# A change to a kernel

A Trainium2 kernel in raw Bass. Each change is traced through the code before it is run; then its result is given, and at the end why.

## The inputs

The reference program's inputs, by name, type and shape:

~~~text
x: float32 [8, 512, 256]
ctx_512: float32 [8, 1601, 128]
L0_attn_Wq: float32 [256, 16, 64]
L0_attn_Wkv_down: float32 [256, 64]
L0_attn_Wk_up: float32 [64, 16, 64]
L0_attn_Wv_up: float32 [64, 16, 64]
L0_attn_Wout: float32 [16, 64, 256]
L0_xattn_Wk: float32 [256, 256]
L0_xattn_bk: float32 [256]
L0_xattn_Wq: float32 [256, 256]
L0_xattn_bq: float32 [256]
L0_xattn_Wv: float32 [256, 256]
L0_xattn_bv: float32 [256]
L0_xattn_Wck: float32 [128, 256]
L0_xattn_bck: float32 [256]
L0_xattn_Wcq: float32 [256, 256]
L0_xattn_bcq: float32 [256]
L0_xattn_Wcv: float32 [128, 256]
L0_xattn_bcv: float32 [256]
L0_xattn_Wp: float32 [256, 256]
L0_xattn_bp: float32 [256]
L0_ffn_router_w: float32 [8, 256]
L0_ffn_router_b: float32 [8]
L0_ffn_experts_inter: float32 [7, 256, 1024]
L0_ffn_experts_out: float32 [7, 1024, 256]
~~~

## The kernel

This version passes the check below. Parts that the changes do not touch are left out, as marked.

~~~python
from contextlib import ExitStack
import concourse.bass as bass
from concourse import mybir
F32 = mybir.dt.float32
F32R = mybir.dt.float32r
BF16 = mybir.dt.bfloat16
I32 = mybir.dt.int32
U32 = mybir.dt.uint32
ALU = mybir.AluOpType
ACT = mybir.ActivationFunctionType
AX = mybir.AxisListType
P = 128
B, S, D = 8, 512, 256
DC = D // P
TT = S // P
H0, HD, LD = 16, 64, 64
PAIRS = H0 // 2
H1, HW = 16, 16
QUADS = H1 // 4
SC, CW = 1601, 128
SCP = SC + 1
CT = -(-SC // P)
LAST = SC - (CT - 1) * P
CH = TT + CT
# ... lines 25 to 27 left out
SLOTS = NX * CAP
# ... lines 29 to 35 left out
class Resources:
    def __init__(self, nc, ctx):
        self.nc, self.ctx = nc, ctx
    def sb(self, name, shape, dt):
        return self.ctx.enter_context(self.nc.sbuf_tensor(name, shape, dt))
    def ps(self, name, shape, dt=F32):
        return self.ctx.enter_context(self.nc.psum_tensor(name, shape, dt))
    def sem(self, name):
        return self.ctx.enter_context(self.nc.semaphore(name))
class Chain:
    def __init__(self, engine, sem, first, passed=None):
        self.engine, self.sem, self.first, self.n, self.passed = engine, sem, first, 0, passed
# ... lines 48 to 53 left out
def at_least(engine, sem, value):
    if not isinstance(value, int) or value > 0:
        engine.wait_ge(sem, value)
def wait_apart(engine, passed, sem, value):
    engine.wait_ge(sem, value)
    engine.sem_inc(passed, 1)
# ... lines 60 to 75 left out
        last = nc.vector.bn_stats(w["stats"][:, t, :], x[:, t, :])
    link(last, apart=True)
    for t in range(TT):
        last = nc.vector.bn_aggr(w["mv"][:, t, :], w["stats"][:, t, :])
# ... lines 80 to 92 left out
        last = nc.vector.tensor_scalar(xn[:, t, :], x[:, t, :], w["mv"][:, t, 0:1], w["rstd"][:, t:t + 1],
                                       ALU.subtract, ALU.mult)
# ... lines 95 to 116 left out
def prepare(nc, g, i):
    with ExitStack() as ctx:
# ... lines 119 to 162 left out
        def _(pool):
            nc.gpsimd.memset(g["ident"][:, :], 0.0).then_inc(id_set, 1)
            nc.gpsimd.memset(g["identb"][:, :], 0.0).then_inc(id_set, 1)
            nc.gpsimd.memset(g["mask_t"][:, :], 0.0).then_inc(id_set, 1)
            nc.gpsimd.memset(g["mask_n"][:, :], 0.0).then_inc(id_set, 1)
            nc.gpsimd.memset(g["before"][:, :], 1.0).then_inc(id_set, 1)
            pool.wait_ge(id_set, 5)
            for m in ("ident", "identb"):
                nc.gpsimd.affine_select(out=g[m][:, :], in_=g[m][:, :], compare_op=ALU.not_equal, fill=1.0, base=0,
                                        pattern=[[-1, P]], channel_multiplier=1).then_inc(const_set, 1)
            nc.gpsimd.affine_select(out=g["mask_t"][:, :], in_=g["mask_t"][:, :], compare_op=ALU.is_ge, fill=MASKED,
                                    base=0, pattern=[[1, P]], channel_multiplier=-1).then_inc(const_set, 1)
            nc.gpsimd.affine_select(out=g["mask_n"][:, :], in_=g["mask_n"][:, :], compare_op=ALU.is_ge, fill=MASKED,
                                    base=0, pattern=[[-1, P]], channel_multiplier=1).then_inc(const_set, 1)
            nc.gpsimd.affine_select(out=g["before"][:, :], in_=g["before"][:, :], compare_op=ALU.is_gt, fill=0.0,
                                    base=0, pattern=[[1, P]], channel_multiplier=-1).then_inc(const_set, 1)
            nc.gpsimd.iota(g["tok"][:, :], pattern=[[P, TT]], base=0, channel_multiplier=1).then_inc(const_set, 1)
            nc.gpsimd.iota(g["slot0"][:, :, :], pattern=[[0, TT], [CAP, NE]], base=-FAR, channel_multiplier=0).then_inc(const_set, 1)
            nc.gpsimd.iota(g["prio"][:, :, :], pattern=[[0, TT], [-1, NE]], base=NE, channel_multiplier=0).then_inc(const_set, 1)
            nc.gpsimd.iota(none_tok[:, :, :], pattern=[[1, SLOTS // P], [0, 1]], base=B * S,
                           channel_multiplier=SLOTS // P).then_inc(const_set, 1)
# ... lines 184 to 235 left out
                    last = nc.tensor.transpose(pB[:, n, q * LD:(q + 1) * LD], w[:, q * P:(q + 1) * P], g["ident"][0:LD, 0:LD])
# ... lines 237 to 239 left out
                last = nc.tensor.transpose(pB[:, 2, c * NE:(c + 1) * NE], rw[:, c * P:(c + 1) * P], g["ident"][0:NE, 0:NE])
# ... lines 241 to 256 left out
def latent_stage(nc, g, i):
    with ExitStack() as ctx:
# ... lines 259 to 261 left out
        K = 2
# ... lines 263 to 268 left out
        ll = r.sb("a_ll", [LD, S], F32R)
        v = r.sb("a_v", [P, TT, LD], F32)
        pT = r.ps("a_pT", [P, DC, S])
        pL = r.ps("a_pL", [P, S])
        pV = r.ps("a_pV", [P, TT, LD])
# ... lines 274 to 277 left out
        lat_out, passed = r.sem("a_lat_out"), r.sem("a_passed")
# ... lines 279 to 282 left out
        NORM_AT, TURN_AT = (0, 2, 4), PAIRS - 2
        @block.sync
        def _(sp):
# ... lines 286 to 290 left out
            def batch(b, k, follow):
                wait_apart(sp, passed, low, b * JOBS + 1)
                wait_apart(sp, passed, v_ready, b + 1)
# ... lines 294 to 296 left out
                for half in range(2):
                    wait_apart(sp, passed, low, b * JOBS + 1 + (half + 1) * HALF)
                    mine = slice(half * HALF, (half + 1) * HALF)
                    for src, dst in ((qh, g["q0h"]), (ql, g["q0l"])):
                        sp.dma_start(dst[bass.ds(b * PAIRS + half * HALF, HALF)].rearrange("q p n -> p q n"),
                                     src[:, mine, :].bitcast(F32)).then_inc(q_out[half], 16)
                    if half == 0 and follow >= 2:
                        wait_apart(sp, passed, xn_ready, b + 2)
# ... lines 305 to 311 left out
        def _(dve):
            def norm_part(b, chain, part):
                if part == 0:
                    dve.wait_ge(x_in, b * 16 + 16)
                    norm_stats(nc, chain, x, w)
                elif part == 1:
# ... lines 318 to 325 left out
            chain = Chain(dve, chain_s, 0, passed)
            for part in range(3):
                norm_part(0, chain, part)
            split_x(0, 0)
            def batch(b, k, follow):
                chain = Chain(dve, chain_s, (b + 1) * LN_LINKS, passed)
                at_least(dve, lat_out, b * 48)
                dve.wait_ge(high, b * JOBS + 1)
                nc.vector.tensor_tensor(ll[:, :], pL[0:LD, :], lh[0:LD, :].bitcast(F32), ALU.subtract).then_inc(low, 1)
                for q in range(PAIRS):
                    if q in NORM_AT and follow:
                        norm_part(b + 1, chain, NORM_AT.index(q))
                    if q == TURN_AT and follow:
# ... lines 339 to 345 left out
        def _(act):
            def turned(b, k):
                act.wait_ge(tr_done, b + 1)
                for d in range(DC):
                    nc.scalar.activation(xh[k][:, d, :], pT[:, d, :], ACT.Copy).then_inc(x_high, 1)
            turned(0, 0)
            def batch(b, k, follow):
                at_least(act, lat_out, b * 48)
                act.wait_ge(lat_done, b + 1)
                nc.scalar.activation(lh[:, :], pL[:, :], ACT.Copy).then_inc(high, 1)
                act.wait_ge(v_done, b + 1)
                nc.scalar.activation(v[:, :, :], pV[:, :, :], ACT.Copy).then_inc(v_ready, 1)
                for q in range(PAIRS):
                    if q == TURN_AT and follow:
                        turned(b + 1, 1 - k)
# ... lines 361 to 363 left out
                    nc.scalar.activation(qh[:, q, :], pQ[:, q % 4, :], ACT.Copy).then_inc(high, 1)
            slotted_steps(act, B, K, batch)
        @block.tensor
        def _(pe):
            def turn(b):
                pe.wait_ge(xn_ready, b + 1)
                at_least(pe, x_low, b * DC)
                transpose_tokens(nc, xn, g["ident"], pT).then_inc(tr_done, 1)
            turn(0)
            def batch(b, k, follow):
                pe.wait_ge(x_low, b * DC + DC)
                at_least(pe, low, b * JOBS - JOBS + 1)
                for d in range(DC):
                    last = three_passes(nc, pL[:, :], (g["ddh"][:, d, :, :], g["ddl"][:, d, :, :]), (xh[k][:, d, :], xl[k][:, d, :]),
                                        d == 0, d == DC - 1)
                last.then_inc(lat_done, 1)
                at_least(pe, v_ready, b)
                for t in range(TT):
                    for d in range(DC):
                        toks = slice(t * P, (t + 1) * P)
                        last = three_passes(nc, pV[:, t, :], (xh[k][:, d, toks], xl[k][:, d, toks]),
                                            (g["ddh"][:, d, 0, :], g["ddl"][:, d, 0, :]), d == 0, d == DC - 1)
                last.then_inc(v_done, 1)
                for q in range(PAIRS):
                    if q == TURN_AT and follow:
                        turn(b + 1)
                    at_least(pe, low, b * JOBS + q - 2 if q >= 4 else b * JOBS + q - 3)
                    for d in range(DC):
                        cols = slice(q * P, (q + 1) * P)
                        last = three_passes(nc, pQ[:, q % 4, :], (g["wth"][:, d, cols], g["wtl"][:, d, cols]),
                                            (xh[k][:, d, :], xl[k][:, d, :]), d == 0, d == DC - 1)
                    last.then_inc(q_done, 1)
            slotted_steps(pe, B, K, batch)
def latent_attention(nc, g):
    with ExitStack() as ctx:
        r = Resources(nc, ctx)
        K = 4
        q1 = [r.sb(f"b_q1_{k}", [P, 2, S], F32R) for k in range(K)]
        R = 96
        q2 = [r.sb(f"b_q2_{k}", [R + 1, 2, S], F32R) for k in range(K)]
        k1 = [r.sb(f"b_k1_{k}", [P, S], F32R) for k in range(K)]
        k2 = [r.sb(f"b_k2_{k}", [R + 1, S], F32R) for k in range(K)]
        v = [r.sb(f"b_v_{k}", [P, TT, LD], F32) for k in range(K)]
# ... lines 407 to 427 stand in the diff
            slotted_steps(engine, STEPS, K, body)
        @block.sync
        def _(sp):
            def load(it, k):
                for src, dst in ((g["q0h"], q1[k][0:LD]), (g["q0l"], q1[k][LD:P]), (g["q0h"], q2[k][0:LD])):
                    sp.dma_start(dst.bitcast(F32), src[it].rearrange("(a d) n -> d a n", a=2)).then_inc(loaded[k], 16)
# ... lines 434 to 534 stand in the diff
                    pe.wait_ge(row_in[k], (it // K) * 16 + 16)
                at_least(pe, exp_done, it * TT + j - 1)
# ... lines 537 to 575 stand in the diff
        z = r.sb("c_z", [P, PAIRS, S], F32)
        x = r.sb("c_x", [P, TT, D], F32)
        xn = r.sb("c_xn", [P, TT, D], F32)
        xnT = r.sb("c_xnT", [P, DC, S], F32)
        c = r.sb("c_ctx", [P, CT, CW], F32)
        cT = r.sb("c_ctxT", [P, SC], F32)
        w = ln_work(r, "c")
        sh = r.sb("c_sh", [P, 3, DC, S], F32R)
        sl = r.sb("c_sl", [P, 3, DC, S], F32R)
        ch = r.sb("c_ch", [P, DC, SCP], F32R)
        cl = r.sb("c_cl", [P, DC, SCP], F32R)
        vx = r.sb("c_vx", [P, CH, H1, 2 * HW], F32)
        pO = r.ps("c_pO", [P, TT, D])
        pT = r.ps("c_pT", [P, DC, S])
        pJ = r.ps("c_pJ", [P, 4, 512])
        z_in, x_in, c_in, chain_s, ones_set = (r.sem(n) for n in ("c_z_in", "c_x_in", "c_c_in", "c_chain", "c_ones_set"))
        o_done, xn_ready, tr_done, xnT_ready = (r.sem(n) for n in ("c_o_done", "c_xn_ready", "c_tr_done", "c_xnT_ready"))
        job_done, high, low, vals, ctr = (r.sem(n) for n in ("c_job_done", "c_high", "c_low", "c_vals", "c_ctr"))
        keys_out, cvals_out, vals_out, passed = (r.sem(n) for n in ("c_keys_out", "c_cvals_out", "c_vals_out", "c_passed"))
        splits_out = [r.sem(f"c_splits_out_{t}") for t in range(3)]
        block = ctx.enter_context(nc.Block())
        jobs = [("ctx", n) for n in range(-(-CT // 4))]
        jobs += [("key", m, n) for m in range(DC) for n in range(4)]
        jobs += [("cval", n) for n in range(-(-CT // 2))]
        jobs += [("split", t, m) for t in range(3) for m in range(DC)]
        jobs += [("val", n) for n in range(TT // 2)]
        NJ = len(jobs)
        OUTPUT_AT, NORM_AT, TURN_AT = 0, (0, 1, 8, 13), 17
        kinds = {"ctx": ("ctx",), "split": ("key", "split"), "value": ("cval", "val")}
        def count(kind, upto):
            return sum(1 for q in jobs[:upto] if q[0] in kinds[kind])
        NCTX, NSPL, NVAL = (count(n, NJ) for n in ("ctx", "split", "value"))
        NCOL = [(0, 400), (400, 400), (800, 400), (1200, 401)]
        NKEY, NCV = sum(q[0] == "key" for q in jobs), sum(q[0] == "cval" for q in jobs)
        def freed(engine, b, n):
            kind = jobs[n][0]
            if kind == "ctx":
                engine.wait_ge(ctr, b * NCTX + count("ctx", n + 1))
            elif kind in ("key", "split"):
# ... lines 615 to 618 left out
        def _(sp):
# ... lines 620 to 622 left out
            def load_z(b):
                sp.dma_start(z[:, :, :], g["z0"][bass.ds(b * PAIRS, PAIRS)].rearrange("q p n -> p q n")).then_inc(z_in, 16)
            def load_x(b):
                sp.dma_start(x[:, :, :], i["x"][b].rearrange("(t p) d -> p t d", p=P)).then_inc(x_in, 16)
            def batch(b, follow):
                if follow:
                    wait_apart(sp, passed, ctr, b * NCTX + NCTX)
                    load_context(b + 1)
                    wait_apart(sp, passed, o_done, b + 1)
                    load_z(b + 1)
                    wait_apart(sp, passed, xn_ready, b + 1)
                    load_x(b + 1)
                wait_apart(sp, passed, low, b * NSPL + NKEY)
                for src, dst in ((ch, g["c1h"]), (cl, g["c1l"])):
                    view = dst[bass.ds(b * QUADS, QUADS)].rearrange("(m a) r n -> (a r) m n", a=2)
                    sp.dma_start(view[:, :, 0:SC], src[:, :, 0:SC].bitcast(F32)).then_inc(keys_out, 16)
                    sp.dma_start(view[:, :, SC:SCP], src[:, :, SC - 1:SC].bitcast(F32), allow_slow_non_contiguous=True).then_inc(keys_out, 16)
                wait_apart(sp, passed, vals, b * NVAL + NCV)
                sp.wait_ge(ones_set, 1)
# ... lines 642 to 645 left out
                for t in range(3):
                    wait_apart(sp, passed, low, b * NSPL + NKEY + (t + 1) * DC)
                    for src, dst in ((sh, g["s1h"]), (sl, g["s1l"])):
                        sp.dma_start(dst[t, bass.ds(b * QUADS, QUADS)].rearrange("(m a) r n -> (a r) m n", a=2),
                                     src[:, t, :, :].bitcast(F32)).then_inc(splits_out[t], 16)
                wait_apart(sp, passed, vals, b * NVAL + NVAL)
# ... lines 652 to 666 left out
        def _(pool):
            nc.gpsimd.memset(vx[:, :, :, HW:2 * HW], 1.0).then_inc(ones_set, 1)
        @block.scalar
        def _(act):
            def batch(b):
                for n, job in enumerate(jobs):
                    if job[0] == "ctx":
                        if n == 0:
                            at_least(act, job_done, b * NJ)
                        at_least(act, job_done, b * NJ + n + 1)
                        lo, hi = job[1] * 512, min(SC, job[1] * 512 + 512)
                        nc.scalar.activation(cT[:, lo:hi], pJ[:, n % 4, 0:hi - lo], ACT.Copy).then_inc(ctr, 1)
                    if n == TURN_AT:
                        at_least(act, tr_done, b + 1)
                        for d in range(DC):
                            nc.scalar.activation(xnT[:, d, :], pT[:, d, :], ACT.Copy).then_inc(xnT_ready, 1)
                    if job[0] in ("key", "split"):
                        if job == ("key", 0, 0):
                            at_least(act, keys_out, b * 64)
                        if job[0] == "split" and job[2] == 0:
                            at_least(act, splits_out[job[1]], b * 32)
                        at_least(act, job_done, b * NJ + n + 1)
                        if job[0] == "key":
                            lo, wd = NCOL[job[2]]
                            dst, src, bias = ch[:, job[1], lo:lo + wd], pJ[:, n % 4, 0:wd], g["bias_col"][:, 3, job[1]:job[1] + 1]
                        else:
                            dst, src, bias = sh[:, job[1], job[2], :], pJ[:, n % 4, :], g["bias_col"][:, job[1], job[2]:job[2] + 1]
                        nc.scalar.activation(dst, src, ACT.Identity, bias=bias).then_inc(high, 1)
            batches(act, batch)
        @block.vector
        def _(dve):
            dve.wait_ge(ones_set, 1)
            def batch(b):
                chain = Chain(dve, chain_s, b * (LN_LINKS + 1), passed)
                def norm_part(part):
                    if part == 0:
# ... lines 703 to 705 left out
                        chain.link(nc.vector.tensor_tensor(x[:, :, :].rearrange("p t d -> p (t d)"), x[:, :, :].rearrange("p t d -> p (t d)"),
                                                           pO[:, :, :].rearrange("p t d -> p (t d)"), ALU.add))
                        nc.vector.tensor_tensor(res.rearrange("p (t d) -> p t d", t=TT), x[:, :, :],
                                                g["bias_row"][:, 2, :].unsqueeze(1).broadcast_to([P, TT, D]), ALU.add)
                    elif part == 1:
                        norm_stats(nc, chain, x, w)
                    elif part == 2:
# ... lines 713 to 716 left out
                for n, job in enumerate(jobs):
                    if n in NORM_AT:
                        norm_part(NORM_AT.index(n))
                    if job[0] in ("key", "split"):
                        at_least(dve, high, b * NSPL + count("split", n + 1))
                        if job[0] == "key":
                            lo, wd = NCOL[job[2]]
                            dst, hi_, src, bias = (cl[:, job[1], lo:lo + wd], ch[:, job[1], lo:lo + wd], pJ[:, n % 4, 0:wd],
                                                   g["bias_col"][:, 3, job[1]:job[1] + 1])
                        else:
                            dst, hi_, src, bias = (sl[:, job[1], job[2], :], sh[:, job[1], job[2], :], pJ[:, n % 4, :],
                                                   g["bias_col"][:, job[1], job[2]:job[2] + 1])
                        nc.vector.scalar_tensor_tensor(out=dst, in0=src, scalar=bias, in1=hi_.bitcast(F32),
                                                       op0=ALU.add, op1=ALU.subtract).then_inc(low, 1)
                    if job[0] in ("cval", "val"):
                        if job[1] == 0:
                            done, each = (cvals_out, 32) if job[0] == "cval" else (vals_out, 16)
                            at_least(dve, done, b * each * QUADS)
                        at_least(dve, job_done, b * NJ + n + 1)
                        for a in range(2):
                            tile = 2 * job[1] + a
                            if job[0] == "cval" and tile >= CT:
                                continue
                            rows = LAST if job[0] == "cval" and tile == CT - 1 else P
                            at, row = (tile + TT, 1) if job[0] == "cval" else (tile, 0)
# ... lines 742 to 747 left out
        def _(pe):
            def batch(b):
                for n, job in enumerate(jobs):
# ... lines 751 to 756 left out
                    slot = pJ[:, n % 4, :]
                    if job[0] == "ctx":
# ... lines 759 to 762 left out
                                last = nc.tensor.transpose(slot[:, q * P:q * P + rows], c[0:rows, t, :], g["ident"][0:rows, 0:rows])
                        last.then_inc(job_done, 1)
# ... lines 765 to 772 left out
                    if job[0] == "key":
                        at_least(pe, ctr, b * NCTX + NCTX)
                        lo, wd = NCOL[job[2]]
                        nc.tensor.matmul(slot[:, 0:wd], g["xWck"][:, job[1] * P:(job[1] + 1) * P], cT[:, lo:lo + wd],
                                         start=True, stop=True).then_inc(job_done, 1)
                    if job[0] == "cval":
# ... lines 779 to 784 left out
                        last.then_inc(job_done, 1)
                    if n == TURN_AT:
                        at_least(pe, xn_ready, b + 1)
                        at_least(pe, xnT_ready, b * DC)
                        transpose_tokens(nc, xn, g["ident"], pT).then_inc(tr_done, 1)
                    if job == ("split", 0, 0):
                        at_least(pe, xnT_ready, b * DC + DC)
                    if job[0] == "split":
# ... lines 793 to 796 left out
                        last.then_inc(job_done, 1)
                    if job[0] == "val":
# ... lines 799 to 803 left out
                        last.then_inc(job_done, 1)
            batches(pe, batch)
def mixed_attention(nc, g):
    with ExitStack() as ctx:
        r = Resources(nc, ctx)
        K = 2
        R = 96
# ... lines 811 to 815 left out
        part = [r.sb(f"d_part_{k}", [P, 4 * TT, 4], F32) for k in range(K)]
        negm = [r.sb(f"d_negm_{k}", [P, 8 * TT], F32) for k in range(K)]
        mT = [r.sb(f"d_mT_{k}", [4 * TT, 2, P], F32R) for k in range(K)]
        z = [r.sb(f"d_z_{k}", [P, TT * 4, HW], F32) for k in range(K)]
        prob = r.sb("d_prob", [P, 2, 4, S], F32)
        y = r.sb("d_y", [P, 2, S], F32)
        rec = r.sb("d_rec", [P, 2, TT * 4], F32)
        mean = r.sb("d_mean", [P, TT * 4, HW], F32)
        RING = 3
        pM = r.ps("d_pM", [P, RING, S])
        pS = r.ps("d_pS", [P, 2, 2, S])
        pY = r.ps("d_pY", [P, S])
        in_self, in_cross, in_v, self_row, cross_row, stored = (
            [r.sem(f"d_{n}_{k}") for k in range(K)] for n in ("in_self", "in_cross", "in_v", "self_row", "cross_row", "stored"))
        job_done, job_read, comb = (r.sem(n) for n in ("d_job_done", "d_job_read", "d_comb"))
        self_set, cross_set = ([r.sem(f"d_{n}_{k}") for k in range(K)] for n in ("self_set", "cross_set"))
        st_done, exp_done, pv_done, y_ready, rec_done, mean_done, z_part = (r.sem(n) for n in (
            "d_st_done", "d_exp_done", "d_pv_done", "d_y_ready", "d_rec_done", "d_mean_done", "d_z_part"))
        block = ctx.enter_context(nc.Block())
        STEPS = B * QUADS
        SELF, NK = 4 * TT, len(KCOLS)
        CROSS = [("cross", n) for n in range(SELF * NK)]
        MAXIMA = [("self", n) for n in range(SELF)] + CROSS[:4] + [("turn", 0)] + CROSS[4:]
        MJ = len(MAXIMA)
        TURN, EARLY, LATE = 3, 9, 45
        def is_first(it, n=0):
            return isinstance(it, int) and it == n
        def step_jobs(first, last):
            jobs = list(MAXIMA) if not last else []
            jobs.insert(min(TURN, len(jobs)), ("turn", 1))
            if not first:
                jobs.insert(min(EARLY, len(jobs)), ("sums", 1))
            jobs.insert(min(LATE, len(jobs)), ("sums", 0))
            return jobs
        def first_job(it):
            return MJ if is_first(it) else MJ - 1 + (MJ + 3) * it
        def turned(it, which, last=False):
            return first_job(it) + step_jobs(is_first(it), last).index(("turn", which)) + 1
        def before(it, n):
# ... lines 855 to 861 left out
        def _(sp):
            def stack(dst, parts, it, sem):
                for row, src in enumerate(parts):
                    sp.dma_start(dst[row * HW:(row + 1) * HW, :, :].bitcast(F32), src[it].rearrange("(h d) n -> d h n", h=4)).then_inc(sem, 16)
# ... lines 866 to 874 left out
            def row(k, which):
                q, done = ((qs, self_row), (qc, cross_row))[which]
                sp.dma_start(q[k][R:R + 1, :, :].bitcast(F32), mT[k][:, which, :].bitcast(F32)).then_inc(done[k], 16)
# ... lines 878 to 881 left out
            sp.wait_ge(job_read, MAXIMA.index(("turn", 0)) + 1)
            row(0, 0)
            def body(it, k, follow):
                sp.wait_ge(job_read, turned(it, 1, follow == 0))
                row(k, 1)
                if follow >= 2:
                    sp.wait_ge(st_done, it * 2 * CH + 2 * TT)
                    load_self(it + 2, k)
                if follow >= 1:
                    sp.wait_ge(job_read, turned(it, 0))
                    row(1 - k, 0)
                if follow >= 2:
                    sp.wait_ge(st_done, it * 2 * CH + 2 * CH)
                    load_cross(it + 2, k)
                    sp.wait_ge(pv_done, it * CH + CH)
                    load_v(it + 2, k)
            steps(sp, body)
        def fill(engine, stack, k, value, done):
# ... lines 900 to 907 left out
            def body(it, k, follow):
                pool.wait_ge(z_part, 2 * it + 2)
                pool.dma_start(g["z1"][it], z[k][:, :, :].rearrange("p a b -> p (a b)")).then_inc(stored[k], 16)
# ... lines 911 to 914 left out
        def _(dve):
# ... lines 916 to 918 left out
            def read_max(k, kind, n, number, slot):
                dve.wait_ge(job_done, number + 1)
                if kind == "self":
                    nc.vector.tensor_reduce(negm[k][:, n:n + 1], pM[:, slot, 0:P * (n % TT + 1)], AX.X, ALU.max,
                                            negate=True).then_inc(job_read, 1)
                elif kind == "cross":
                    nc.vector.tensor_reduce(part[k][:, n // NK, n % NK:n % NK + 1], pM[:, slot, 0:KCOLS[n % NK][1]], AX.X,
                                            ALU.max, negate=True).then_inc(job_read, 1)
                    if n == SELF * NK - 1:
                        dve.wait_ge(job_read, number + 1)
                        nc.vector.tensor_reduce(negm[k][:, SELF:2 * SELF], part[k][:, :, :], AX.X, ALU.min).then_inc(comb, 1)
                else:
                    nc.vector.tensor_copy(mT[k][:, n, :], pM[0:SELF, slot, 0:P]).then_inc(job_read, 1)
            def read_sums(it, k, cross, number, slot):
                sums = pM[:, slot, :].rearrange("p (a b) -> p a b", b=2 * HW)
# ... lines 934 to 948 left out
            def body(it, k, follow):
                for n, (kind, m) in enumerate(step_jobs(is_first(it), follow == 0)):
                    number, slot = first_job(it) + n, n % RING
                    if kind != "sums":
                        read_max(k if (kind, m) == ("turn", 1) else 1 - k, kind, m, number, slot)
                    else:
                        read_sums(it - m, 1 - k if m else k, m, number, slot)
# ... lines 956 to 963 left out
        def _(act):
            def copy_sums(it, cross):
                act.wait_ge(pv_done, it * CH + (CH if cross else TT))
                at_least(act, z_part, 2 * it - 1 + cross)
                nc.scalar.activation(y[:, cross, :], pY[:, :], ACT.Copy).then_inc(y_ready, 1)
            def body(it, k, follow):
                for c in range(CH):
                    _, _, lo, n = chunk(c)
                    for a in range(2):
                        act.wait_ge(st_done, (it * CH + c) * 2 + a + 1)
                        nc.scalar.activation(prob[0:n, (k * CH + c) % 2, 2 * a:2 * a + 2, lo:S], pS[0:n, a, :, lo:S], ACT.Exp,
                                             scale=HW ** -0.5).then_inc(exp_done, 1)
                    if c == 0 and not is_first(it):
                        copy_sums(it - 1, 1)
                    if c == TT:
                        copy_sums(it, 0)
# ... lines 980 to 982 left out
        def _(pe):
# ... lines 984 to 993 left out
                    nc.tensor.matmul(pM[:, slot, P * t:P * (t + 1)], g["identb"][:, :], g["mask_n"][:, :],
                                     start=False, stop=True).then_inc(job_done, 1)
# ... lines 996 to 1004 left out
                    nc.tensor.transpose(pM[0:SELF, slot, 0:P], negm[k][:, 0:SELF], g["ident"][:, :]).then_inc(job_done, 1)
                else:
                    pe.wait_ge(comb, it + 1)
                    nc.tensor.transpose(pM[0:SELF, slot, 0:P], negm[k][:, SELF:2 * SELF], g["ident"][:, :]).then_inc(job_done, 1)
# ... lines 1009 to 1011 left out
                    last = nc.tensor.transpose(pM[:, slot, t * P:(t + 1) * P], y[:, cross, t * P:(t + 1) * P], g["ident"][:, :])
# ... lines 1013 to 1017 left out
            def values(it, k, c):
                cross, j, lo, n = chunk(c)
                if c == 0:
                    pe.wait_ge(in_v[k], (it // K) * 32 + 32)
                if j == 0:
                    at_least(pe, y_ready, 2 * it + cross)
                pe.wait_ge(exp_done, (it * CH + c) * 2 + 2)
                for h in range(4):
                    last = nc.tensor.matmul(pY[32 * h:32 * h + 32, lo:S], v[k][0:n, c, 32 * h:32 * h + 32],
                                            prob[0:n, (k * CH + c) % 2, h, lo:S], start=j == 0, stop=c in (TT - 1, CH - 1))
                last.then_inc(pv_done, 1)
            def body(it, k, follow):
                jobs = step_jobs(is_first(it), follow == 0)
                shares, made = 5 * CH, 0
                def jobs_upto(share):
                    nonlocal made
                    upto = min(len(jobs), -(-len(jobs) * share // shares)) if follow else (share > 2) + (share > 8) + (share >= shares // 2)
                    for n in range(made, min(upto, len(jobs))):
                        kind, m = jobs[n]
                        number = first_job(it) + n
# ... lines 1038 to 1058 left out
                            last = nc.tensor.matmul(pS[:, a, h % 2, lo:lo + P], g["identb"][:, :], g["mask_t"][:, :],
                                                    start=False, stop=True)
# ... lines 1061 to 1077 left out
        K = 2
# ... lines 1079 to 1087 left out
        lg, wt, rest, eq, s1, s2, gt, both, where, pick = (small(n) for n in (
            "lg", "wt", "rest", "eq", "s1", "s2", "gt", "both", "where", "pick"))
# ... lines 1090 to 1101 left out
        lg_done, lg_ready, ex_ready, mask_ready, pos_done, copied, sent_ready, o_ready, sent, stored = (r.sem(n) for n in (
            "e_lg_done", "e_lg_ready", "e_ex_ready", "e_mask_ready", "e_pos_done", "e_copied", "e_sent_ready", "e_o_ready",
            "e_sent", "e_stored"))
        zt_done, zT_ready, passed = r.sem("e_zt_done"), r.sem("e_zT_ready"), r.sem("e_passed")
# ... lines 1106 to 1233 left out
                        last = nc.tensor.transpose(pZ[:, d, t * P:(t + 1) * P], z[k][:, t, d * P:(d + 1) * P], g["ident"][:, :])
# ... lines 1235 to 1257 left out
                    nc.tensor.matmul(pC[:, t, :], g["before"][:, :], mask[:, t, :], start=True, stop=False)
# ... lines 1259 to 1293 left out
        K = WEIGHT_SLOTS
# ... lines 1295 to 1308 left out
        tr_done, h_done, o_done, y_ready, added = (r.sem(n) for n in ("f_tr_done", "f_h_done", "f_o_done", "f_y_ready", "f_added"))
        passed = r.sem("f_passed")
# ... lines 1311 to 1323 left out
            def body(e, k):
                wait_apart(sp, passed, wo_low, e - K + 1)
                load_weights(sp, g, i, e, k)
                wait_apart(sp, passed, added, (e - K + 1) * 16 * CTT)
                load_rows(e, k)
# ... lines 1329 to 1342 left out
                        last = nc.tensor.transpose(pT[:, d, t * P:(t + 1) * P], rows[k][:, t, d * P:(d + 1) * P], g["ident"][:, :])
                last.then_inc(tr_done, 1)
            turn(0, 0)
            def body(e, k, follow):
                pe.wait_ge(wi_low, e + 1)
                pe.wait_ge(x_low, e * DC + DC)
                for f in range(FC):
                    at_least(pe, h_low, e * FC + f - 3)
                    for d in range(DC):
                        cols = slice(f * P, (f + 1) * P)
                        last = three_passes(nc, pH[:, f % 4, :], (wih[:, d, cols], wil[:, d, cols]), (xh[:, d, :], xl[:, d, :]),
                                            d == 0, d == DC - 1)
                    last.then_inc(h_done, 1)
                pe.wait_ge(wo_low, e + 1)
                pe.wait_ge(h_low, e * FC + FC)
                at_least(pe, y_ready, e)
                for t in range(CTT):
                    if t == CTT - 1 and follow:
                        turn(e + 1, 1 - k)
                    for f in range(FC):
                        toks = slice(t * P, (t + 1) * P)
                        last = three_passes(nc, pO[:, t, :], (hh[:, f, toks], hl[:, f, toks]), (woh[:, f, :], wol[:, f, :]),
                                            f == 0, f == FC - 1)
                last.then_inc(o_done, 1)
# ... lines 1367 to 1379 left out
            def body(e, k, follow):
                for f in range(FC):
                    if f == SPLIT_WO:
                        at_least(act, o_done, e)
                        nc.scalar.activation(woh[:, :, :], wo[k][:, :, :], ACT.Copy).then_inc(wo_high, 1)
                    act.wait_ge(h_done, e * FC + f + 1)
                    if f == 0:
                        at_least(act, o_done, e)
                    nc.scalar.activation(hh[:, f, :], pH[:, f % 4, :], ACT.Relu).then_inc(h_high, 1)
                if follow:
                    split_wi(e + 1, 1 - k)
                    split_x(e + 1)
# ... lines 1392 to 1403 left out
            def body(e, k, follow):
                for f in range(FC):
                    if f == SPLIT_WO:
                        dve.wait_ge(wo_high, e + 1)
                        nc.vector.tensor_tensor(wol[:, :, :], wo[k][:, :, :], woh[:, :, :].bitcast(F32), ALU.subtract).then_inc(wo_low, 1)
                    dve.wait_ge(h_high, e * FC + f + 1)
                    nc.vector.scalar_tensor_tensor(out=hl[:, f, :], in0=pH[:, f % 4, :], scalar=0.0, in1=hh[:, f, :].bitcast(F32),
                                                   op0=ALU.max, op1=ALU.subtract).then_inc(h_low, 1)
                if follow:
                    split_wi(e + 1, 1 - k)
                    split_x(e + 1)
                dve.wait_ge(o_done, e + 1)
                at_least(dve, added, (e - K + 1) * 16 * CTT)
                for t in range(CTT):
                    last = nc.vector.tensor_scalar(y[k][:, t, :], pO[:, t, :], rows[k][:, t, D:D + 1], None, ALU.mult)
                last.then_inc(y_ready, 1)
# ... lines 1420 to 1422 left out
            def body(e, k, follow):
                pool.wait_ge(y_ready, e + 1)
                at_least(pool, added, e * 16 * CTT)
                pool.sem_inc(passed, 1)
                for t in range(CTT):
                    pool.indirect_dma_start(
                        out=i["out"].rearrange("b s d -> (b s) d"),
                        out_offset=bass.IndirectOffsetOnAxis(ap=rows[k][:, t, D + 1:D + 2].bitcast(U32), axis=0),
                        in_=y[k][:, t, :], in_offset=None, bounds_check=B * S - 1, oob_is_err=False,
                        compute_op=ALU.add).then_inc(added, 16)
# ... lines 1433 to 1447 left out
            "ident": r.sb("ident", [P, P], F32), "identb": r.sb("identb", [P, P], BF16),
            "mask_t": r.sb("mask_t", [P, P], BF16), "mask_n": r.sb("mask_n", [P, P], BF16),
            "before": r.sb("before", [P, P], BF16), "onesb": r.sb("onesb", [P, P], BF16), "ones": r.sb("ones", [P, P], F32),
# ... lines 1451 to 1500 left out
~~~

## The check

Each version is built for the chip and then run in the instruction-level simulator with its race detector on. The run must end, and the outputs must be finite and agree with the reference within bounds. A version can fail by a data race, a semaphore race, a deadlock, NaN or inf, wrong values, a read of memory that it has not written, or a refusal by the build. The simulator fills memory that was never written with NaN and refuses most reads of bytes that still belong to an earlier tile. The race detector takes semaphore waits and drains, with what follows from them, as order. Queue order serves between TensorE's matmuls and transposes, except in the row-tile case below; on another engine it does not order a compute instruction's write after an earlier compute instruction's read, whatever the distance. It also counts as data races, when nothing orders them, two engines on one PSUM bank and 32-partition quadrant, reads included; two matmuls from different row tiles of one tiling mode into one bank and quadrant; and two Pool instructions in which different Q7 cores both read or both write the same 16 partitions, the cores being counted from each operand's start partition. A wait on an engine's compute instruction covers its earlier compute instructions. Most reads of SBUF or PSUM bytes last written under another tensor's name are refused, padding included.

## Change 1, to the kernel above

~~~diff
--- before.py
+++ after.py
@@ -407,21 +407,35 @@
         negm = [r.sb(f"b_negm_{k}", [P, 2 * TT], F32) for k in range(K)]
         mT = [r.sb(f"b_mT_{k}", [2 * TT, P], F32R) for k in range(K)]
         z = [r.sb(f"b_z_{k}", [P, S], F32) for k in range(K)]
-        prob = r.sb("b_prob", [P, TT, 2, S], F32)
-        y = [r.sb(f"b_y_{k}", [P, 2, S], F32) for k in range(2)]
+        prob = [r.sb(f"b_prob_{k}", [P, TT, 2, S], F32) for k in range(2)]
+        acc = [r.sb(f"b_acc_{k}", [P, 2, S - P], F32) for k in range(2)]
+        y = [r.sb(f"b_y_{k}", [P, S], F32) for k in range(2)]
         rec = [r.sb(f"b_rec_{k}", [P, S], F32) for k in range(2)]
         pM = r.ps("b_pM", [P, 2, S])
         pS = r.ps("b_pS", [P, 2, 2, S])
         pY = r.ps("b_pY", [P, 2, S])
         loaded, row_in, stored = ([r.sem(f"b_{n}_{k}") for k in range(K)] for n in ("loaded", "row_in", "stored"))
-        ones_set, max_mm, max_red, mT_ready = (r.sem(n) for n in ("b_ones_set", "b_max_mm", "b_max_red", "b_mT_ready"))
-        st_done, exp_done, pv_done, y_ready, rec_done, z_ready = (r.sem(n) for n in (
-            "b_st_done", "b_exp_done", "b_pv_done", "b_y_ready", "b_rec_done", "b_z_ready"))
+        ones_set, job_done, job_read, passed = (r.sem(n) for n in ("b_ones_set", "b_job_done", "b_job_read", "b_passed"))
+        st_done, exp_done, cut_done, acc_done, pv_done, sums_done, y_ready, rec_done, z_ready = (r.sem(n) for n in (
+            "b_st_done", "b_exp_done", "b_cut_done", "b_acc_done", "b_pv_done", "b_sums_done", "b_y_ready", "b_rec_done", "b_z_ready"))
         block = ctx.enter_context(nc.Block())
         STEPS = B * PAIRS
-        MJ = 2 * TT + 1
         LOADS = 6
         PIECES = 4
+        ADDS = TT - 1
+        MAXIMA = [("both", t) for t in range(2)] + [("one", t, h) for t in range(2, TT) for h in range(2)]
+        TURN = ("turn",)
+        TURN_AT = 2
+        OPENING = [(0, job) for job in MAXIMA + [TURN]] + [(1, job) for job in MAXIMA]
+        def step_jobs(follow):
+            jobs = list(MAXIMA) if follow >= 2 else []
+            if follow >= 1:
+                jobs.insert(min(TURN_AT, len(jobs)), TURN)
+            return jobs
+        def first_job(it):
+            return len(OPENING) + it * (len(MAXIMA) + 1)
+        def turned(it, follow):
+            return first_job(it) + step_jobs(follow).index(TURN) + 1
         def is_first(it):
             return isinstance(it, int) and it == 0
         def steps(engine, body):
@@ -434,101 +448,139 @@
                 sp.dma_start(k1[k][:, :].bitcast(F32), g["lat_h"][it // PAIRS]).then_inc(loaded[k], 16)
                 sp.dma_start(k2[k][0:LD, :].bitcast(F32), g["lat_l"][it // PAIRS]).then_inc(loaded[k], 16)
                 sp.dma_start(v[k][:, :, :], g["lat_v"][it // PAIRS]).then_inc(loaded[k], 16)
-            def row(it, k):
-                sp.wait_ge(mT_ready, it + 1)
+            def row(k):
                 sp.dma_start(q2[k][R:R + 1, :, :].bitcast(F32), mT[k][:, :].bitcast(F32)).then_inc(row_in[k], 16)
             for n in range(3):
                 load(n, n)
-            row(0, 0)
-            row(1, 1)
+            sp.wait_ge(job_read, len(MAXIMA) + 1)
+            row(0)
             def body(it, k, follow):
+                if follow >= 1:
+                    sp.wait_ge(job_read, turned(it, follow))
+                    row((k + 1) % K)
                 if follow >= 3:
                     at_least(sp, pv_done, it * TT)
                     load(it + 3, (k + 3) % K)
-                if follow >= 2:
-                    row(it + 2, (k + 2) % K)
             steps(sp, body)
         @block.gpsimd
         def _(pool):
-            def body(it, k, follow):
+            def cut(it, k, j):
+                wait_apart(pool, passed, exp_done, it * TT + j + 1)
+                diagonal = prob[k % 2][:, j, :, P * j:P * (j + 1)]
+                nc.gpsimd.affine_select(out=diagonal, in_=diagonal, compare_op=ALU.is_ge, fill=0.0, base=0,
+                                        pattern=[[0, 2], [1, P]], channel_multiplier=-1).then_inc(cut_done, 1)
+                pool.wait_ge(cut_done, it * TT + j + 1)
+            def add(it, k, j):
+                cols = acc[k % 2][:, :, P * (j - 1):S - P]
+                if j == 1:
+                    before = prob[k % 2][:, 0, :, P:S]
+                else:
+                    pool.wait_ge(acc_done, it * ADDS + j - 1)
+                    before = cols
+                nc.gpsimd.tensor_tensor(cols, before, prob[k % 2][:, j, :, P * j:S], ALU.add).then_inc(acc_done, 1)
+            def scale(it, k):
+                pool.wait_ge(y_ready, it + 1)
                 pool.wait_ge(rec_done, PIECES * it + PIECES)
                 at_least(pool, stored[k], (it // K) * 16)
-                nc.gpsimd.tensor_tensor(z[k][:, :], y[k % 2][:, 0, :], rec[k % 2][:, :], ALU.mult).then_inc(z_ready, 1)
-                pool.wait_ge(z_ready, it + 1)
-                pool.dma_start(g["z0"][it], z[k][:, :]).then_inc(stored[k], 16)
+                nc.gpsimd.tensor_tensor(z[k][:, :], y[k % 2][:, :], rec[k % 2][:, :], ALU.mult).then_inc(z_ready, 1)
+            def body(it, k, follow):
+                for j in range(TT):
+                    cut(it, k, j)
+                    if j >= 1:
+                        add(it, k, j)
+                if not is_first(it):
+                    scale(it - 1, (k - 1) % K)
             steps(pool, body)
-            for k in range(K):
-                pool.wait_ge(stored[k], 16 * STEPS // K)
+            scale(STEPS - 1, K - 1)
         @block.vector
         def _(dve):
             for k in range(K):
                 nc.vector.memset(q2[k][LD:R, :, :].bitcast(F32), 0.0)
                 last = nc.vector.memset(k2[k][LD:R + 1, :].bitcast(F32), 1.0)
             last.then_inc(ones_set, 1)
-            def read_max(it, k, j):
-                slot = (k * MJ + j) % 2
-                dve.wait_ge(max_mm, it * MJ + j + 1)
-                if j < 2 * TT:
-                    nc.vector.tensor_reduce(negm[k][:, j:j + 1], pM[:, slot, 0:P * (j % TT + 1)], AX.X, ALU.max,
-                                            negate=True).then_inc(max_red, 1)
+            def read_max(k, job, number, slot):
+                dve.wait_ge(job_done, number + 1)
+                if job[0] == "both":
+                    w = P * (job[1] + 1)
+                    nc.vector.tensor_reduce(negm[k][:, job[1]:2 * TT:TT], pM[:, slot, 0:2 * w].rearrange("p (h n) -> p h n", h=2),
+                                            AX.X, ALU.max, negate=True).then_inc(job_read, 1)
+                elif job[0] == "one":
+                    t, h = job[1:]
+                    c = h * TT + t
+                    nc.vector.tensor_reduce(negm[k][:, c:c + 1], pM[:, slot, 0:P * (t + 1)], AX.X, ALU.max,
+                                            negate=True).then_inc(job_read, 1)
                 else:
-                    nc.vector.tensor_copy(mT[k][:, :], pM[0:2 * TT, slot, 0:P]).then_inc(mT_ready, 1)
+                    nc.vector.tensor_copy(mT[k][:, :], pM[0:2 * TT, slot, 0:P]).then_inc(job_read, 1)
             def reciprocals(it, k, piece):
                 if piece == 0:
-                    dve.wait_ge(y_ready, it + 1)
+                    dve.wait_ge(sums_done, it + 1)
                 part = slice(piece * S // PIECES, (piece + 1) * S // PIECES)
-                nc.vector.reciprocal(rec[k % 2][:, part], y[k % 2][:, 1, part]).then_inc(rec_done, 1)
-            for n in range(2):
-                for j in range(MJ):
-                    read_max(n, n, j)
+                nc.vector.reciprocal(rec[k % 2][:, part], pY[:, 1, part]).then_inc(rec_done, 1)
+            for number, (k, job) in enumerate(OPENING):
+                read_max(k, job, number, number % 2)
             def body(it, k, follow):
-                for j in range(MJ):
-                    if follow >= 2:
-                        read_max(it + 2, (k + 2) % K, j)
-                    if not is_first(it) and j >= MJ - PIECES:
-                        reciprocals(it - 1, k - 1, j - (MJ - PIECES))
+                jobs = step_jobs(follow)
+                for n in range(len(MAXIMA) + 1):
+                    if n < len(jobs):
+                        job = jobs[n]
+                        read_max((k + 1) % K if job == TURN else (k + 2) % K, job, first_job(it) + n, (first_job(k) + n) % 2)
+                    piece = n - (len(MAXIMA) + 1 - PIECES)
+                    if piece >= 0 and not is_first(it):
+                        reciprocals(it - 1, (k - 1) % K, piece)
             steps(dve, body)
             for piece in range(PIECES):
                 reciprocals(STEPS - 1, K - 1, piece)
         @block.scalar
         def _(act):
-            def copy_sums(it, k):
+            def copy_values(it, k):
                 act.wait_ge(pv_done, it * TT + TT)
                 at_least(act, z_ready, it - 1)
-                nc.scalar.activation(y[k % 2][:, :, :], pY[:, :, :], ACT.Copy).then_inc(y_ready, 1)
+                nc.scalar.activation(y[k % 2][:, :], pY[:, 0, :], ACT.Copy).then_inc(y_ready, 1)
+            def store(it, k):
+                act.wait_ge(z_ready, it + 1)
+                act.dma_start(g["z0"][it], z[k][:, :]).then_inc(stored[k], 16)
             def body(it, k, follow):
                 for j in range(TT):
                     act.wait_ge(st_done, it * TT + j + 1)
-                    nc.scalar.activation(prob[:, j, :, P * j:S], pS[:, j % 2, :, P * j:S], ACT.Exp, scale=HD ** -0.5).then_inc(exp_done, 1)
+                    nc.scalar.activation(prob[k % 2][:, j, :, P * j:S], pS[:, j % 2, :, P * j:S], ACT.Exp, scale=HD ** -0.5).then_inc(exp_done, 1)
                     if j == 1 and not is_first(it):
-                        copy_sums(it - 1, k - 1)
+                        copy_values(it - 1, (k - 1) % K)
+                    if j == 2 and not (isinstance(it, int) and it < 2):
+                        store(it - 2, (k - 2) % K)
             steps(act, body)
-            copy_sums(STEPS - 1, K - 1)
+            copy_values(STEPS - 1, K - 1)
+            for n in range(2):
+                store(STEPS - 2 + n, K - 2 + n)
+            for k in range(K):
+                act.wait_ge(stored[k], 16 * STEPS // K)
         @block.tensor
         def _(pe):
-            def max_job(it, k, j):
-                slot = (k * MJ + j) % 2
-                if j == 0:
+            def max_job(it, k, job, number, slot):
+                if job == MAXIMA[0]:
                     pe.wait_ge(loaded[k], (it // K) * (16 * LOADS) + 16 * LOADS)
-                if not (isinstance(it, int) and it == 0 and j < 2):
-                    if j >= 2:
-                        pe.wait_ge(max_red, it * (MJ - 1) + j - 1)
-                    elif j == 1:
-                        pe.wait_ge(mT_ready, it)
-                    else:
-                        pe.wait_ge(max_red, it * (MJ - 1))
-                if j < 2 * TT:
-                    h, t = j // TT, j % TT
-                    nc.tensor.matmul(pM[:, slot, 0:P * (t + 1)], q1[k][:, h, t * P:(t + 1) * P], k1[k][:, 0:P * (t + 1)],
-                                     start=True, stop=False)
-                    nc.tensor.matmul(pM[:, slot, P * t:P * (t + 1)], g["identb"][:, :], g["mask_n"][:, :],
-                                     start=False, stop=True).then_inc(max_mm, 1)
+                if not (isinstance(number, int) and number < 2):
+                    pe.wait_ge(job_read, number - 1)
+                if job[0] == "both":
+                    t = job[1]
+                    w = P * (t + 1)
+                    for h in range(2):
+                        nc.tensor.matmul(pM[:, slot, h * w:(h + 1) * w], q1[k][:, h, t * P:(t + 1) * P], k1[k][:, 0:w],
+                                         start=h == 0, stop=False, skip_group_check=True)
+                    diagonal = pM[:, slot, 0:2 * w].rearrange("p (h n) -> p h n", h=2)[:, :, P * t:w]
+                    nc.tensor.matmul(diagonal, g["identb"][:, :], g["mask_n"][:, :].unsqueeze(1).broadcast_to([P, 2, P]),
+                                     start=False, stop=True, skip_group_check=True).then_inc(job_done, 1)
+                elif job[0] == "one":
+                    t, h = job[1:]
+                    w = P * (t + 1)
+                    nc.tensor.matmul(pM[:, slot, 0:w], q1[k][:, h, t * P:(t + 1) * P], k1[k][:, 0:w], start=True, stop=False)
+                    nc.tensor.matmul(pM[:, slot, P * t:w], g["identb"][:, :], g["mask_n"][:, :],
+                                     start=False, stop=True).then_inc(job_done, 1)
                 else:
-                    pe.wait_ge(max_red, it * (MJ - 1) + MJ - 1)
-                    nc.tensor.transpose(pM[0:2 * TT, slot, 0:P], negm[k][:, :], g["ident"][:, :]).then_inc(max_mm, 1)
-            for n in range(2):
-                for j in range(MJ):
-                    max_job(n, n, j)
+                    nc.tensor.transpose(pM[0:2 * TT, slot, 0:P], negm[k][:, :], g["ident"][:, :]).then_inc(job_done, 1)
+            for number, (k, job) in enumerate(OPENING):
+                if job == TURN:
+                    pe.wait_ge(job_read, len(MAXIMA))
+                max_job(k, k, job, number, number % 2)
             def scores(it, k, j, then):
                 if j == 0:
                     pe.wait_ge(ones_set, 1)
@@ -537,39 +589,50 @@
                 for h in range(2):
                     out = pS[:, j % 2, h, P * j:S]
                     nc.tensor.matmul(out, k1[k][:, P * j:P * (j + 1)], q1[k][:, h, P * j:S], start=True, stop=False)
-                    nc.tensor.matmul(out, k2[k][:, P * j:P * (j + 1)], q2[k][:, h, P * j:S], start=False, stop=False)
-                    last = nc.tensor.matmul(pS[:, j % 2, h, P * j:P * (j + 1)], g["identb"][:, :], g["mask_t"][:, :],
-                                            start=False, stop=True)
+                    last = nc.tensor.matmul(out, k2[k][:, P * j:P * (j + 1)], q2[k][:, h, P * j:S], start=False, stop=True)
                     if h == 1:
                         last.then_inc(st_done, 1)
-                    then(1)
+                    then()
             def values(it, k, j):
-                pe.wait_ge(exp_done, it * TT + j + 1)
+                pe.wait_ge(cut_done, it * TT + j + 1)
                 if j == 0:
                     at_least(pe, y_ready, it)
-                for n, w in enumerate((v[k][:, j, :], g["ones"][:, 0:LD])):
+                for h in range(2):
+                    last = nc.tensor.matmul(pY[h * LD:(h + 1) * LD, 0, P * j:S], v[k][:, j, :], prob[k % 2][:, j, h, P * j:S],
+                                            start=j == 0, stop=j == TT - 1)
+                last.then_inc(pv_done, 1)
+            def sums(it, k):
+                pe.wait_ge(acc_done, it * ADDS + ADDS)
+                at_least(pe, rec_done, PIECES * it)
+                for lo, hi, src in ((0, P, prob[k % 2][:, 0, :, 0:P]), (P, S, acc[k % 2][:, :, :])):
                     for h in range(2):
-                        last = nc.tensor.matmul(pY[h * LD:(h + 1) * LD, n, P * j:S], w, prob[:, j, h, P * j:S],
-                                                start=j == 0, stop=j == TT - 1)
-                last.then_inc(pv_done, 1)
+                        last = nc.tensor.matmul(pY[h * LD:(h + 1) * LD, 1, lo:hi], g["ones"][:, 0:LD], src[:, h, :],
+                                                start=True, stop=True)
+                last.then_inc(sums_done, 1)
             def body(it, k, follow):
+                jobs = step_jobs(follow)
                 made = 0
-                def some(n):
+                def one():
                     nonlocal made
-                    for j in range(made, min(made + n, MJ if follow >= 2 else 0)):
-                        max_job(it + 2, (k + 2) % K, j)
-                    made += n
+                    if made < len(jobs):
+                        job = jobs[made]
+                        ahead = 1 if job == TURN else 2
+                        if job == TURN and made == 0:
+                            pe.wait_ge(job_read, first_job(it))
+                        max_job(it + ahead, (k + ahead) % K, job, first_job(it) + made, (first_job(k) + made) % 2)
+                    made += 1
                 for j in range(TT):
-                    scores(it, k, j, some)
+                    scores(it, k, j, one)
                     if j >= 2:
                         values(it, k, j - 2)
                     elif not is_first(it):
-                        values(it - 1, k - 1, j + 2)
-                    if j == 1:
-                        some(1)
+                        values(it - 1, (k - 1) % K, j + 2)
+                        if j == 1:
+                            sums(it - 1, (k - 1) % K)
             steps(pe, body)
             for j in range(TT - 2, TT):
                 values(STEPS - 1, K - 1, j)
+            sums(STEPS - 1, K - 1)
 def cross_stage(nc, g, i):
     with ExitStack() as ctx:
         r = Resources(nc, ctx)
~~~

### Trace

1. Hunk 1 (allocations and names):
 - `prob` becomes two tensors, `acc` is new ([P, 2, 384], two of them), and `y` shrinks to [P, S].
 - The semaphores `job_done`, `job_read`, `passed`, `cut_done`, `acc_done` and `sums_done` are new. The maxima become a job list with `OPENING`, `step_jobs`, `first_job` and `turned`.
 Hunk 2, by engine:
 - SP: `row` moves to one step ahead.
 - Pool: `cut`, `add` and `scale`; the store leaves Pool.
 - DVE: `read_max` over jobs; `reciprocals` reads `pY[:, 1, part]`.
 - ACT: `copy_values` and `store`.
 - PE: `max_job` over `pM` slots.
 Hunk 3 (PE):
 - The `mask_t` matmul in `scores` goes; `values` writes only `pY` bank 0.
 - `sums` writes bank 1; `one` paces the jobs.

2. Space. Per partition, `prob` grows from 16384 to 32768 bytes, `acc` adds 2*2*384*4 = 6144, and `y` falls from 8192 to 4096. The listed tensors of this stage come to 110720 bytes. The globals are left out, so the full total cannot be formed; usable SBUF is about 208 KiB. PSUM is unchanged: `pM` 2 + `pS` 4 + `pY` 2 = 8 banks.

3. Job numbers. `MAXIMA` has 2 + 4 = 6 entries and `OPENING` has 7 + 6 = 13. `first_job(it)` = 13 + 7*it. Slots use `(first_job(k) + n) % 2`, and four steps add 28, an even number, so k stands for it. Opening job 12 takes slot 0 and job 13 takes slot 1. With follow 1 the list is only TURN, numbered `first_job(it)`, and the step before it had all 7, so no gap in the numbers arises.

4. Slot reuse in `pM`. PE does `pe.wait_ge(job_read, number - 1)`, so reads 0..number-2 are over, the last one in this slot. DVE waits `job_done, number + 1`. PE and DVE never share a bank.

5. TURN data. In body(it) TURN transposes negm of it+1. Those maxima are jobs of body(it-1), up to `first_job(it) - 1`. TURN has n = 2 and waits job_read >= first_job(it)+1, which covers them. When `made == 0` the extra `pe.wait_ge(job_read, first_job(it))` covers them. In the opening, TURN is number 6 and waits 6. Body(0) turns step 1, whose maxima are 7..12, and 14 reads are awaited. All closed.

6. "both" job: are bits and shapes right? t=1 gives w=256, and the two heads fill columns 0:256 and 256:512, one bank. h=0 starts and clears the bank's bits; h=1 with `start=False` finds its columns clear and overwrites, one of the two idioms in the Trainium skill's page "PSUM — Partial Sum Buffer". The mask matmul writes [:, :, P*t:w], shape [P, 2, P], against a broadcast [P, 2, P], and adds where bits are set. The reduce gives [P, 2] into `negm[k][:, t:8:4]`, columns t and t+4, which agrees with `c = h * TT + t`. Closed.

7. The dropped mask. Scores above the diagonal now reach Exp unmasked. `cut` keeps `-p + i >= 0`, query at or after key, the same rule as `mask_t`, and fills 0.0. Could Exp overflow first? The scale is 64 ** -0.5 = 1/8, so the excess over the row maximum would have to pass about 700. Normalised inputs make that remote. The residual risk is small.

8. Pool work. `cut` j waits exp_done it*4+j+1, then waits its own cut_done before `add` reads the diagonal. `add` j=1: prob 0 columns 128:512 plus prob 1 128:512 into acc 0:384. j=2: acc 128:384 with prob 2 256:512. j=3: acc 256:384 with prob 3 384:512. Widths agree. The in-place adds wait acc_done it*3+j-1. All operands start at partition 0, so each core keeps to its own partitions. They are all in SBUF, so Pool may reach them.

9. `sums`. Columns 0:128 come from prob 0, and 128:512 from acc; acc_done 3*it+3 is awaited, and the last cut was awaited by `values`. Two `start=True` matmuls share a bank and quadrants: the second clears bits, not data, and each group is a single matmul, so nothing is lost. Bank 1 reuse waits rec_done 4*it, meaning all pieces of it-1. Bank 0 reuse waits y_ready it. ACT reads bank 0, DVE bank 1. Closed.

10. Is prob/acc reuse at it+2 ordered? exp(it+2, 0) waits st_done of scores(it+2, 0). On PE, values(it, 2..3) and sums(it) come in body(it+1), earlier, and the wait covers them. sums(it) had waited for all Pool adds of it, so Pool's reads are over too. The Pool write to acc follows exp_done of it+2. Closed.

11. rec and y reuse. DVE writes rec[k%2] for it+2 with no direct wait on z_ready. Is that unordered against scale(it)'s read? reciprocals(it+2) waits sums_done it+3, sums(it+2) waits acc_done of it+2, and ACT's `store(it)` at j=2 of body(it+2) waits z_ready it+1 before exp j=3, which cut j=3 needs and values(it+2, 3) needs before sums. An explicit chain exists. y: copy_values(it+2) waits z_ready it+1. z: scale waits stored[k] for the store four steps back.

12. Deadlock walk, middle step. PE makes four jobs in scores j=0,1, then values(it-1, 3) and sums(it-1). DVE reads jobs 0..3, then piece 0 waits sums_done it: available. PE's jobs 4 and 5 need reads through n=2 and n=3, both before piece 0; job 6 needs n=4, after piece 0 only. sums(it-1) needs Pool adds of body(it-1), which precede scale(it-2). ACT's store(it-2) in body(it) needs scale(it-2) at the end of Pool body(it-1), whose rec comes from DVE body(it-1). No cycle. SP: TURN is the third `one`, in j=1, before pv_done it*4 is needed. Its row for it+1 is awaited only by scores(it+1).

13. SP writes. The row into q2[(k+1)%K] follows TURN's job_done through job_read, so scores(it-3) are over. load(it+3) reuses slot it-1 after pv_done it*4. mT is rewritten four steps later, after PE waited row_in.

14. First and last trips. `store` is skipped for integers below 2, so steps 0 and 1 must be unrolled by `slotted_steps`, whose body is left out; `is_first` shows that step 0 is an integer, and the static slot k with K=4 fits a peel by whole groups. Tail: ACT's last body stores step 61, then `copy_values` handles 63 and the loop stores 62 and 63 with slots 2 and 3. Pool's last scale is 63. ACT waits stored[k] = 16*64/4 = 256, which is 16 stores of 16.

15. Weighing. The riskiest new access is the DVE write of rec against Pool's read in `scale`, closed by `pe.wait_ge(acc_done, it * ADDS + ADDS)` together with ACT's z_ready wait. What remains uncertain is the unseen peel and the unseen SBUF total; no printed line fails. A pass is expected.

Verdict before the run: it passes the check (chance of passing: 85 in 100).

### Result

The version passed the check. It also gave the right result on a Trainium2 chip.

## Why change 1 passed

A near version failed with a data race:

~~~text
RaceCondition: Single-core race (core 0)
READ(b_negm_3) without proper synchronization with prior op WRITE(b_negm_3) which is DVE instruction #1007, but this READ is only synchronized with DVE instructions through #1005.
Prior Instruction I-2707 : DVE TensorReduce wait:S[b_job_done]>=447 out=[dt.float32@b_negm_3_set+7:[[8, 128], [1, 1]]] in=[dt.float32@b_pM_set:[[1024, 128], [1, 512]]] op=AluOpType.max axis=AxisListType.X negate=True  update:S[b_job_read]++1
[cut]
~~~

From that version to this one:

~~~diff
--- before.py
+++ after.py
@@ -416,5 +416,5 @@
         pY = r.ps("b_pY", [P, 2, S])
         loaded, row_in, stored = ([r.sem(f"b_{n}_{k}") for k in range(K)] for n in ("loaded", "row_in", "stored"))
-        ones_set, job_done, job_read = (r.sem(n) for n in ("b_ones_set", "b_job_done", "b_job_read"))
+        ones_set, job_done, job_read, passed = (r.sem(n) for n in ("b_ones_set", "b_job_done", "b_job_read", "b_passed"))
         st_done, exp_done, cut_done, acc_done, pv_done, sums_done, y_ready, rec_done, z_ready = (r.sem(n) for n in (
             "b_st_done", "b_exp_done", "b_cut_done", "b_acc_done", "b_pv_done", "b_sums_done", "b_y_ready", "b_rec_done", "b_z_ready"))
@@ -466,5 +466,5 @@
         def _(pool):
             def cut(it, k, j):
-                pool.wait_ge(exp_done, it * TT + j + 1)
+                wait_apart(pool, passed, exp_done, it * TT + j + 1)
                 diagonal = prob[k % 2][:, j, :, P * j:P * (j + 1)]
                 nc.gpsimd.affine_select(out=diagonal, in_=diagonal, compare_op=ALU.is_ge, fill=0.0, base=0,
@@ -618,4 +618,6 @@
                         job = jobs[made]
                         ahead = 1 if job == TURN else 2
+                        if job == TURN and made == 0:
+                            pe.wait_ge(job_read, first_job(it))
                         max_job(it + ahead, (k + ahead) % K, job, first_job(it) + made, (first_job(k) + made) % 2)
                     made += 1
~~~

The easiest place to break is the turn in the second-to-last step. There `step_jobs(1)` is only `[TURN]`, so the turn has number `first_job(62)` = 13 + 7*62 = 447. `max_job` then waits `pe.wait_ge(job_read, number - 1)`, that is 446, which covers jobs 0 to 445. The transpose reads all of `negm` of step 63, slot 3, whose last maximum is job 446.

The near version's message fits this. The prior write waits `S[b_job_done]>=447`, which is job 446, and writes `b_negm_3_set+7`, the last column. The cut message does not name the reader, but in the printed code only the turn's transpose reads `negm`. DVE #1005 is the read of job 445, since one reciprocal piece stands between it and #1007, and that is as far as a wait of 446 reaches.

The added `pe.wait_ge(job_read, first_job(it))` under `made == 0` waits 447 and covers job 446. The other changed lines, `passed` and `wait_apart` in `cut`, concern Pool's wait on `exp_done` and do not touch `negm` or `job_read`. In steps with all seven jobs the turn is number `first_job(it) + 2` and waits `first_job(it) + 1`, so the slot wait already covers the maxima. In the opening, `pe.wait_ge(job_read, len(MAXIMA))` does so.

The rule is the check's: between engines, order comes from semaphore waits and drains, with what follows from them. The counts come from the code. No chip run of the near version is shown.

The trace in hindsight. The forecast was right. Step 5 decided it: it separates the turn at n = 2 from the case `made == 0` and closes the latter with `pe.wait_ge(job_read, first_job(it))`, the line the near version lacked. Step 15 ranked the `rec` reuse as riskiest; its chain in step 11 holds.

Recounts agree: 110720 bytes, 13 opening jobs, 28 jobs per four steps, 256 on `stored[k]`. Step 14 rested on the left-out body of `slotted_steps`, step 2 on left-out globals, and step 7 on a guess about score size. The passing run settles the peel and space doubts, and the score size for the tested inputs; the correct chip result supports the latter two there.

To carry over. When a job list shortens in the last steps, recompute what a slot-reuse wait such as `number - 1` covers for each list length, and check that it still reaches the producer of the data the job reads.
